# A change to a kernel

A Trainium2 kernel in raw Bass. Each change is traced through the code before it is run; then its result is given, and at the end why.

## The inputs

From the reference program:

~~~python
kernel_name = 'mk_hybrid_d1_jaxref_r8_02cb15'
~~~

The reference program's inputs, by name, type and shape:

~~~text
L0_attn_a_x: float32 [2, 1024, 256]
L0_attn_a_w_qkv: float32 [256, 288]
L0_attn_a_b_qkv: float32 [288]
L0_attn_a_w_fc: float32 [256, 256]
L0_attn_a_b_fc: float32 [256]
L0_attn_b_Wq: float32 [256, 256]
L0_attn_b_Wk: float32 [256, 256]
L0_attn_b_Wv: float32 [256, 256]
L0_attn_b_Wo: float32 [256, 256]
L0_ffn_w12: float32 [8, 256, 256]
L0_ffn_w3: float32 [8, 256, 128]
L0_ffn_router_w: float32 [8, 256]
L0_ffn_expert_bias: float32 [8]
L0_ffn_sw1: float32 [1024, 256]
L0_ffn_sw2: float32 [1024, 256]
L0_ffn_sw3: float32 [256, 1024]
~~~

## The kernel

This version passes the check below. Parts that the changes do not touch are left out, as marked.

~~~python
from contextlib import ExitStack
import numpy as np
import concourse.bass as bass
from concourse import mybir
F32 = mybir.dt.float32
F32R = mybir.dt.float32r
BF16 = mybir.dt.bfloat16
U16 = mybir.dt.uint16
U32 = mybir.dt.uint32
ACT = mybir.ActivationFunctionType
ALU = mybir.AluOpType
AX = mybir.AxisListType
NB, N, E = 2, 1024, 256
H, D = 16, 16
P = 128
T = NB * N
TT = T // P
CH = 512
NCH = T // CH
TC = CH // P
KE = E // P
G = H // 4
STEPS = NB * G
QT = N // P
HALF = QT // 2
NEXP = 8
SHARED = 8
UNITS = SHARED + NEXP
FS = SHARED * NCH
RING = 3
# ... lines 31 to 36 stand in the diff
ROUTE_BEHIND = {0: (0, 1), 1: (2, 3), 2: (4, 5), 6: (6,), 7: (7,)}
FIND_BEHIND = {3: (0, 1), 4: (2, 3), 5: (4, 5)}
FIND = 9
EXPERT_BEHIND = {4: 6, 6: 7}
COMBINE_BEHIND = {e: 2 for e in range(19, 32)}
WIDTH = 3 * E
ROUTE = 2 * TT + 32
EPS = 1e-5
NEG = -1e30
ROWS = 96
ALIBI = 6
# ... lines 48 to 50 left out
SBANKS = 3
KM_BANKS = (0, 1, 2)
SU_BANKS = (3, 6, 7)
def score_units():
    units = []
    for qt in range(QT):
        if qt >= HALF:
            units += [(qt, 0, j, 1, CH, False) for j in range(4)]
        width = P * (qt % HALF + 1)
        share = min(4, CH // width)
        units += [(qt, qt // HALF, j, share, width, True) for j in range(0, 4, share)]
    return units
SU = score_units()
NSU = len(SU) + 1
QUADS = [(kt, part) for kt in range(QT) for part in range(kt // HALF, 2)]
PIECES = 4 * len(QUADS)
LAST_QUAD = (QUADS.index((HALF - 1, 0)), QUADS.index((QT - 1, 1)))
def queries(q):
    kt, part = QUADS[q]
    return max(CH * part, P * kt), CH * (part + 1)
def last_quad(S, q):
    kt, part = QUADS[q]
    same = [n for n, (k, a) in enumerate(QUADS) if a == part and k % 2 == kt % 2]
    at = same.index(q)
    n = len(QUADS) * S + same[at - 1] - (len(QUADS) if at == 0 else 0)
    return n if n >= 0 else None
def units_behind_pieces(lead):
    work = np.array([queries(n // 4)[1] - queries(n // 4)[0] + P for n in range(PIECES)], float)
    at = np.append(0, np.arange(STEPS)[:, None] + np.cumsum(work)[None, :] / work.sum())
    cost = np.array([share * width + P for _, _, _, share, width, _ in SU] + [4 * CH], float)
    through = np.cumsum(cost) / cost.sum()
    behind = [[] for _ in at]
    n = 0
    for s in range(1, STEPS):
# ... lines 85 to 90 left out
FC_BEHIND = {10 + 3 * t: t for t in range(QT)}
PV_LAG = 2
PV_BEHIND = 1
INVERT_AT, DIVIDE_AT = (3, 21), (14, 34)
QKV = [[("kv", 0), ("q", 0), ("q", 1)],
       [("q", 0), ("q", 1), ("k", 0), ("k", 1), ("v", 0), ("v", 1)]]
SPLIT = [3, 4]
PBUFS = 6
def qkv_index(l, c, m):
    return (l and NCH * len(QKV[0])) + len(QKV[l]) * c + m
def split_index(l, c, m):
    return (l and NCH * SPLIT[0]) + SPLIT[l] * c + m
def turns(l, s):
    return (l and len(range(s % SBANKS, STEPS, SBANKS))), s // SBANKS + 1
def wait(eng, sem, count):
    if not isinstance(count, int) or count > 0:
        eng.wait_ge(sem, count)
def split_product(pe, out, terms):
    for n, (lh, ll, rh, rl) in enumerate(terms):
        pe.matmul(out, lh, rh, start=n == 0, stop=False)
        pe.matmul(out, ll, rh, start=False, stop=False)
        last = pe.matmul(out, lh, rl, start=False, stop=n == len(terms) - 1)
    return last
def program(nc, x, w_a, b_a, fc_a, b_fc, w_b, fc_b, w_units, router, ebias, iota, consts, slopes, krows, out):
    x_v = x.rearrange("b (t p) e -> p (b t) e", p=P)
    out_v = out.rearrange("b (t p) e -> p (b t) e", p=P)
    w_a_v = w_a.rearrange("(k p) m -> p k m", p=P)
    w_b_v = w_b.rearrange("(k p) m -> p k m", p=P)
    router_v = router.rearrange("(k p) m -> p k m", p=P)
    q_parts = [nc.dram_tensor(f"q_parts{l}", (NB, 3, D, H, N), BF16).ap() for l in range(2)]
    inverses = nc.dram_tensor("inverses", (2 * STEPS, 2, 4, CH), F32).ap()
    k_parts = [nc.dram_tensor(f"k_parts{l}", (NB, 3, D, (1, H)[l], N), BF16).ap() for l in range(2)]
    rows = nc.dram_tensor("rows", (T, E), F32).ap()
    outs = nc.dram_tensor("outs", (SLOTS, E), F32).ap()
    rows_v = rows.rearrange("(t p) e -> p t e", p=P)
    outs_v = outs.rearrange("(i a p) e -> i p a e", a=2, p=P)
    with ExitStack() as ctx:
        def sb(name, shape, dt):
            return ctx.enter_context(nc.sbuf_tensor(name, shape, dt))
        def sem(name):
            return ctx.enter_context(nc.semaphore(name))
        xs = sb("xs", [P, TT, E], F32)
        st = sb("st", [P, TT, 6], F32)
        mv = sb("mv", [P, TT, 2], F32)
        ve = sb("ve", [P, TT], F32)
# ... lines 136 to 146 stand in the diff
        bias_fc = sb("bias_fc", [P, E], F32)
        rt_h, rt_l = (sb(f"rt_{n}", [P, KE, P], F32R) for n in "hl")
        ebb = sb("ebb", [P, NEXP], F32)
        steps_in = sb("steps_in", [P, NEXP + TT + 2 * SPAIRS + P + 1], F32)
        iota8, tile_starts, tile_nos = steps_in[:, 0:NEXP], steps_in[:, NEXP:NEXP + TT], steps_in[:, NEXP + TT:NEXP + TT + 2 * SPAIRS]
        columns, own_row = steps_in[:, NEXP + TT + 2 * SPAIRS:-1], steps_in[:, -1:]
        share = sb("share", [P, 2, TT], F32)
        posf = sb("posf", [P, 2, TT], F32)
        pos = sb("pos", [P, 2, TT], U32)
        pos_part = sb("pos_part", [P, 2, 2 * TT], U32)
        pos_partf = sb("pos_partf", [P, 2, 2 * TT], F32)
        source_f = sb("source_f", [P, 2 * SPAIRS], F32)
        source = sb("source", [P, 2 * SPAIRS], U32)
        tail = sb("tail", [P, 2 * SPAIRS, NEXP], F32)
        owner = sb("owner", [P, 2, 2 * SPAIRS], F32)
        offset = sb("offset", [P, 2 * SPAIRS], U32)
        mc = sb("mc", [P, 2, 4, QT], F32)
        mab = sb("mab", [P, 2, 2, 4, HALF], F32)
        nmx = sb("nmx", [32, 2, 3, P], BF16)
        nmr = sb("nmr", [32, P], F32)
        sums = sb("sums", [32, 2, 2, CH // 8], F32)
        kb = 1024
        size = [32 * kb, 32 * kb, 48 * kb, 32 * kb, 8 * kb, 4 * kb, 6 * kb]
        base = [((nc.sbuf_base + 63) // 64) * 64]
        for n in size:
            base.append(base[-1] + n)
        ctx.enter_context(nc.sbuf_tensor("arena", [P, base[-1] - nc.sbuf_base], mybir.dt.uint8))
        def region(r, plan):
            at, found = base[r], []
            for name, shape, dt in plan:
                found.append(nc.alloc_sbuf_tensor_at(name, shape, dt, offset=at))
                at += int(np.prod(shape[1:])) * (2 if dt == BF16 else 4)
            assert at <= base[r] + size[r], (name, at - base[r])
            return found
        (pt,) = region(0, [("pt", [P, 2, 4, N], F32)])
        xt_h, xt_l = region(0, [(f"xt_{n}", [P, KE, T], F32R) for n in "hl"])
        ot, inv = region(1, [("ot", [P, G // 2, T], F32), ("inv", [P, 2, N], F32)])
        yb, yr, hml = region(1, [("yb", [P, 2, CH], F32), ("yr", [P, 2, CH], F32), ("hml", [P, PBUFS, 3, CH], BF16)])
        (wexp_raw,) = region(1, [("wexp_raw", [P, NEXP * WIDTH], F32)])
        (wexp_l,) = region(1, [("wexp_l", [P, NEXP * WIDTH], F32R)])
        at = base[1] + 24 * kb
# ... lines 188 to 195 left out
        qs, ks = region(2, [(f"{n}s", [P, SBANKS, 4, N], BF16) for n in "qk"])
        (wu,) = region(2, [("wu", [P, RING, 2, WIDTH], F32R)])
        (wu_raw,) = region(2, [("wu_raw", [P, RING, 2, WIDTH], F32)])
        hf, sg = (nc.alloc_sbuf_tensor_at(n, [P, 2, CH], F32, offset=base[2] + (18 + 4 * m) * kb)
                  for m, n in enumerate(("hf", "sg")))
        hh, hl = (nc.alloc_sbuf_tensor_at(n, [P, 2, CH], F32R, offset=base[2] + (26 + 4 * m) * kb)
                  for m, n in enumerate(("hh", "hl")))
        rows_out = nc.alloc_sbuf_tensor_at("rows_out", [P, 3, 2, E], F32, offset=base[2] + 34 * kb)
        in_tile = nc.alloc_sbuf_tensor_at("in_tile", [P, 2 * TT, P], BF16, offset=base[2] + 40 * kb)
        xn2 = nc.alloc_sbuf_tensor_at("xn2", [P, 2, TC, E], F32, offset=base[2] + 34 * kb)
        back = nc.alloc_sbuf_tensor_at("back", [P, GBUFS, E], F32, offset=base[2] + 34 * kb)
# ... lines 207 to 209 left out
        at_tile = nc.alloc_sbuf_tensor_at("at_tile", [P, 2 * TT, 2, 2 * SPAIRS], BF16, offset=base[3] + 24 * kb)
        is_tile = nc.alloc_sbuf_tensor_at("is_tile", [P, 2 * TT, 2 * SPAIRS], BF16, offset=base[3] + 29 * kb)
        sg8 = nc.alloc_sbuf_tensor_at("sg8", [NEXP, NCH, CH], F32, offset=base[3] + 24 * kb)
# ... lines 213 to 220 left out
        su_ps = [ctx.enter_context(nc.psum_tensor(f"su_ps{n}", [P, CH], F32)) for n in range(2)]
        bank = [st_ps[0][:, 0:CH], st_ps[0][:, CH:N], st_ps[1][:, 0:CH], st_ps[1][:, CH:N],
                o_ps[:, 0:CH], o_ps[:, CH:N], su_ps[0][:, :], su_ps[1][:, :]]
        x_in = [sem(f"x_in{c}") for c in range(NCH)]
        bias_in, router_in, inv_zeroed, bias_added = (sem(n) for n in ("bias_in", "router_in", "inv_zeroed", "bias_added"))
        const_in, wraw_in, wfc_in, unit_in = sem("const_in"), sem("wraw_in"), sem("wfc_in"), [sem(f"unit_in{n}") for n in range(RING)]
        const_ready, w_split, ones_set = sem("const_ready"), sem("w_split"), sem("ones_set")
        early_split, unit_high_done, unit_low_done, exp_split, exp_high_done, exp_low_done = (
            sem(n) for n in ("early_split", "unit_high_done", "unit_low_done", "exp_split", "exp_high_done", "exp_low_done"))
        wexp_in, vp_set = [sem(f"wexp_in{e}") for e in range(NEXP)], sem("vp_set")
        rows_kept, find_step, found, found_used, source_done = (
            sem(n) for n in ("rows_kept", "find_step", "found", "found_used", "source_done"))
        rank_done, rank_used, pos_done, owner_done = sem("rank_done"), sem("rank_used"), sem("pos_done"), sem("owner_done")
        rows_arrived, outs_out = [sem(f"rows_arrived{n}") for n in range(RPAIRS)], [sem(f"outs_out{n}") for n in range(3)]
        rtr_done, rxh_done, rxl_done, rup_done, rsilu_done, rh_done, rht_done, rhh_done, rhl_done, rdown_done, ry_done = (
            sem(n) for n in ("rtr_done", "rxh_done", "rxl_done", "rup_done", "rsilu_done", "rh_done", "rht_done",
                             "rhh_done", "rhl_done", "rdown_done", "ry_done"))
        back_in, combined, shared_added = [sem(f"back_in{n}") for n in range(GBUFS)], sem("combined"), sem("shared_added")
        ln_stats, ln_aggr, ln_var, ln_rstd, xn_done = (sem(n) for n in ("ln_stats", "ln_aggr", "ln_var", "ln_rstd", "xn_done"))
        tr_done, xth_done, xtl_done = sem("tr_done"), sem("xth_done"), sem("xtl_done")
        qkv_done, evac_done, vt_done, vc_done = sem("qkv_done"), sem("evac_done"), sem("vt_done"), sem("vc_done")
        high_done, rest_done, mid_done, parts_done = (sem(n) for n in ("high_done", "rest_done", "mid_done", "parts_done"))
        parts_out = [sem(f"parts_out{n}") for n in range(PBUFS)]
        stk_in = [sem(f"stk_in{n}") for n in range(SBANKS)]
        max_in = [sem(f"max_in{n}") for n in range(SBANKS)]
        keys_in = [sem("keys_in0"), sem("keys_in1")]
# ... lines 247 to 253 stand in the diff
            sem(n) for n in ("rt_done", "sig_done", "rtt_done", "rt_used", "rt_step"))
        g_ready, u_ready, silu_done, h_done, hh_done, hl_done, down_done = (
            sem(n) for n in ("g_ready", "u_ready", "silu_done", "h_done", "hh_done", "hl_done", "down_done"))
        out_sent = sem("out_sent")
        def step_no(l, s):
            return STEPS * l + s
        def stk_count(l, s):
            before, own = turns(l, s)
            return 16 * (TERMS * before + (TERMS, 2 * TERMS + 1)[l] * own)
        def max_count(l, s):
            before, own = turns(l, s)
# ... lines 265 to 271 left out
        def unit_turn(f, n):
            return divmod(2 * SHARED * f + n, RING)
        def place(e):
            pair, r = divmod(e, 2 * SHARED)
# ... lines 276 to 280 left out
        block = ctx.enter_context(nc.Block())
        @block.sync
        def _(sp):
            for c in range(NCH):
                sp.dma_start(xs[:, TC * c:TC * c + TC, :], x_v[:, TC * c:TC * c + TC, :]).then_inc(x_in[c], 16)
                if c == 0:
                    sp.dma_start(cst[:, :, :], consts).then_inc(const_in, 16)
# ... lines 288 to 295 left out
            def send_parts(l, c):
                for m in range(SPLIT[l]):
# ... lines 298 to 301 left out
                    b, late = divmod(c, NCH // NB)
                    dst = parts[l][b].rearrange("t d h n -> (d h) t n")
                    rows = D if kind == "kv" else P
                    sp.dma_start(dst[rows * mt:rows * mt + rows, :, CH * late:CH * late + CH],
                                 hml[0:rows, n % PBUFS, :, :]).then_inc(parts_out[n % PBUFS], 16)
            def load_stack(l, s):
                b, g = divmod(s, G)
                for term, (pq, pk) in enumerate(PRODUCTS):
                    rows = slice(D * term, D * term + D)
                    sp.dma_start(qs[rows, s, :, :], q_parts[l][b, pq, :, 4 * g:4 * g + 4, :]).then_inc(stk_in[s], 16)
                    if l:
                        sp.dma_start(ks[rows, s, :, :], k_parts[l][b, pk, :, 4 * g:4 * g + 4, :]).then_inc(stk_in[s], 16)
                if l:
                    sp.dma_start(qs[ROWS:ROWS + ALIBI, s, :, :].bitcast(U16),
                                 slopes[:, 4 * g:4 * g + 4, :]).then_inc(stk_in[s], 16)
            def load_key_rows():
                sp.dma_start(ks[ROWS:ROWS + ALIBI + 3, :, :, :].rearrange("p r j n -> p (r j) n").bitcast(U16),
                             krows.unsqueeze(1).to_broadcast([ALIBI + 3, 4 * SBANKS, N])).then_inc(keys_in[0], 16)
            def load_keys(b):
                for term, (_, pk) in enumerate(PRODUCTS):
                    sp.dma_start(ks[D * term:D * term + D, b, 0, :], k_parts[0][b, pk, :, 0, :]).then_inc(keys_in[b], 16)
                sp.dma_start(ks[ROWS:ROWS + 3, b, 0, :].bitcast(U16), krows[ALIBI:, :]).then_inc(keys_in[b], 16)
            def send_maxima(l, s):
                r, S = s % SBANKS, step_no(l, s)
                sp.wait_ge(nm_done, S + 1)
                for part in range(3):
                    row = ROWS + l * ALIBI + part
                    sp.dma_start(qs[row:row + 1, r, :, :], nmx[:, S % 2, part, :]).then_inc(max_in[r], 16)
            def gather_sums(S, part):
                sp.wait_ge(ou_done, 2 * S + part + 1)
                sp.dma_start(sums[:, 0, part, :], ou[D * (1 - S % 2):P:32, CH * part:CH * part + CH]).then_inc(sums_in, 16)
            def spread_inverses(S, part):
# ... lines 334 to 336 left out
                if S % STEPS == 0 and part == 0:
                    sp.wait_ge(inv_zeroed, S // STEPS + 1)
                for j in range(4):
                    row = 32 * j + D * (S % 2)
                    sp.dma_start(inv[row:row + D, S % 2, CH * part:CH * part + CH],
                                 inverses[S, part, j].partition_broadcast(D)).then_inc(inv_in, 16)
            def attention(l):
# ... lines 344 to 347 left out
                for b in range(NB):
# ... lines 349 to 356 left out
                    else:
                        for s in range(1, SBANKS):
# ... lines 359 to 363 left out
                for s in range(STEPS):
                    S = step_no(l, s)
# ... lines 366 to 371 left out
                    if s + 1 < STEPS:
                        send_maxima(l, s + 1)
                S = step_no(l, STEPS - 1)
                spread_inverses(S, 0)
                sp.wait_ge(st_ready, PIECES * STEPS * (l + 1))
# ... lines 377 to 420 left out
        @block.gpsimd
        def _(pool):
            pool.memset(mhalf[:, :], -0.5).then_inc(ones_set, 1)
            pool.memset(zero[:, :], 0.0).then_inc(ones_set, 1)
            def rstds(p, first=0, end=NCH):
                for c in range(first, end):
                    t = slice(TC * c, TC * c + TC)
                    pool.wait_ge(ln_aggr, TT * p + TC * (c + 1))
                    pool.tensor_scalar(ve[:, t], mv[:, t, 1], EPS, None, ALU.add).then_inc(ln_var, 1)
                    pool.wait_ge(ln_var, NCH * p + c + 1)
                    pool.tensor_tensor(rstd[:, t], ve[:, t], mhalf[:, :], ALU.pow).then_inc(ln_rstd, 1)
            def last_parts(l):
                for y in range(split_index(l, 0, 0), split_index(l, NCH, 0)):
                    pool.wait_ge(mid_done, y + 1)
                    pool.tensor_tensor(hml[:, y % PBUFS, 2, :], yr[:, y % 2, :], hml[:, y % PBUFS, 1, :], ALU.subtract).then_inc(parts_done, 1)
            def zero_inverses(l):
# ... lines 437 to 445 stand in the diff
                if n:
                    pool.wait_ge(wraw_in, 16 * (n + 1))
                    pool.tensor_copy(hi, wraw[:, :, 0:m]).then_inc(w_split, 1)
                pool.wait_ge(w_split, 2 * n + 1)
                pool.tensor_tensor(lo, wraw[:, :, 0:m], hi.bitcast(F32), ALU.subtract).then_inc(w_split, 1)
            def split_unit(f, n):
                turn, r = unit_turn(f, n)
                pool.wait_ge(unit_in[r], 16 * (turn + 1))
                pool.tensor_copy(wu[:, r, 0, :], wu_raw[:, r, 1, :]).then_inc(early_split, 1)
                pool.wait_ge(early_split, 2 * (RING * f + n) + 1)
                pool.tensor_tensor(wu[:, r, 1, :], wu_raw[:, r, 1, :], wu[:, r, 0, :].bitcast(F32), ALU.subtract).then_inc(early_split, 1)
            def split_expert(f, e):
                cols = slice(WIDTH * e, WIDTH * e + WIDTH)
                if e == 0:
                    pool.wait_ge(pv_done, len(QUADS) * STEPS * (f + 1))
# ... lines 461 to 464 left out
            def fetch_rows(f):
                pool.wait_ge(rows_kept, 16 * NCH * (f + 1))
                pool.wait_ge(source_done, f + 1)
                for i in range(SPAIRS):
                    n = SPAIRS * f + i
                    if i >= RPAIRS:
                        pool.wait_ge(rtr_done, n - RPAIRS + 1)
                    for a in range(2):
                        pool.indirect_dma_start(rows_in[:, n % RPAIRS, a, :], None, rows, bass.IndirectOffsetOnAxis(
                            ap=source[:, 2 * i + a:2 * i + a + 1], axis=0)).then_inc(rows_arrived[n % RPAIRS], 16)
            def gather(f):
                for b, count in enumerate(outs_count(SPAIRS * (f + 1))):
                    pool.wait_ge(outs_out[b], count)
                for n in range(2 * TT):
                    t, j = divmod(n, 2)
                    wait(pool, combined, 2 * TT * f + n - GBUFS + 1)
# ... lines 481 to 487 stand in the diff
                split_unit(f, 2)
                for e in range(POOL_EXPERTS):
                    split_expert(f, e)
                fetch_rows(f)
                gather(f)
            pool.wait_ge(ones_set, 2)
            rstds(0, 0, 1)
            split_weights(0, wp_h[:, :, 0:3 * P], wp_l[:, :, 0:3 * P], 3 * P)
            rstds(0, 1)
            last_parts(0)
# ... lines 498 to 511 stand in the diff
            def transpose_chunk(p, c):
                pe.wait_ge(xn_done, TT * p + TC * (c + 1))
                for k in range(KE):
                    out_b, before = tr_bank(p, c, k)
                    if before is not None:
                        pe.wait_ge(xtl_done, KE * NCH * p + before + 1)
                    for t in range(TC):
                        last = pe.transpose(out_b[:, P * t:P * t + P], normal_rows(p, c)[:, t, P * k:P * k + P], ident)
                    last.then_inc(tr_done, 1)
            def qkv(l):
                transpose_chunk(2 * l, 0)
# ... lines 523 to 526 left out
                for c in range(NCH):
                    pe.wait_ge(xtl_done, KE * (NCH * 2 * l + c + 1))
                    tok = slice(CH * c, CH * c + CH)
                    for m, (kind, mt) in enumerate(QKV[l]):
# ... lines 531 to 535 left out
                        if kind == "v":
                            for t in range(2):
                                tt = TC * c + 2 * mt + t
                                ts = slice(P * tt, P * tt + P)
                                last = split_product(pe, out_b[:, E * t:E * t + E], [
                                    (xt_h[:, k, ts], xt_l[:, k, ts], wp_h[:, k, 2 * E:], wp_l[:, k, 2 * E:]) for k in range(KE)])
                        else:
                            col = P * (m if l == 0 else {"q": 0, "k": 2}[kind] + mt)
                            last = split_product(pe, out_b, [
                                (wp_h[:, k, col:col + P], wp_l[:, k, col:col + P], xt_h[:, k, tok], xt_l[:, k, tok])
                                for k in range(KE)])
                        last.then_inc(qkv_done, 1)
                    if l == 0:
                        n = qkv_index(l, c, 0)
                        pe.wait_ge(evac_done, n + 1)
                        for t in range(TC):
                            last = pe.transpose(bank[4 + n % 4][:, 32 * t:32 * t + 32],
                                                yb[0:32, split_index(l, c, 0) % 2, P * t:P * t + P], ident[0:32, 0:32])
                        last.then_inc(vt_done, 1)
                    if c + 2 < NCH:
                        transpose_chunk(2 * l, c + 2)
            def key_stack(l, s):
                return (lambda j: ks[:, s // G, 0, :]) if l == 0 else (lambda j: ks[:, s % SBANKS, j, :])
            def query_major(l, s, u):
                qt, half, j0, share, width, diagonal = SU[u]
                n = NSU * step_no(l, s) + u
                if u == 0:
                    pe.wait_ge(stk_in[s % SBANKS], stk_count(l, s))
                    if l == 0 and s == G:
# ... lines 565 to 567 left out
                rows = ROWS + l * ALIBI
                for a in range(share):
                    c0 = a * width
                    last = pe.matmul(out_b[:, c0:c0 + width], qs[0:rows, s % SBANKS, j0 + a, P * qt:P * qt + P],
                                     key_stack(l, s)(j0 + a)[0:rows, CH * half:CH * half + width],
                                     start=True, stop=not diagonal)
                    if diagonal:
                        last = pe.matmul(out_b[:, c0 + width - P:c0 + width], identb, mask_q, start=False, stop=True)
                last.then_inc(su_ready, 1)
            def transpose_maxima(l, s):
                S = step_no(l, s)
                n = NSU * S + NSU - 1
                pe.wait_ge(mc_done, S + 1)
                pe.wait_ge(su_used, n - len(SU_BANKS) + 1)
                pe.transpose(bank[SU_BANKS[n % len(SU_BANKS)]][0:32, 0:P], mc[:, S % 2, :, :].rearrange("p j t -> p (j t)"), ident).then_inc(su_ready, 1)
            def key_major(l, s, q, j):
                n = PIECES * step_no(l, s) + 4 * q + j
                if q == 0 and j == 0:
                    pe.wait_ge(max_in[s % SBANKS], max_count(l, s))
                wait(pe, p_ready, n - len(KM_BANKS) + 1)
# ... lines 588 to 607 stand in the diff
                                     stop=kt == (QT if part else HALF) - 1)
                last.then_inc(pv_done, 1)
            def attention(l):
                pe.wait_ge(evac_done, qkv_index(l, NCH - 1, len(QKV[l]) - 1) + 1)
                if l == 0:
                    pe.wait_ge(vc_done, NCH)
                pe.wait_ge(keys_in[0], 16 * (TERMS + 1 + l))
                for u in range(NSU - 1):
                    query_major(l, 0, u)
                transpose_maxima(l, 0)
                for ahead, u in UNITS_BEFORE:
                    query_major(l, ahead, u)
                for n in range(PIECES * STEPS):
                    s, piece = divmod(n, PIECES)
                    q, j = divmod(piece, 4)
                    key_major(l, s, q, j)
                    if j == PV_BEHIND and n // 4 >= PV_LAG:
                        values(l, *divmod(n // 4 - PV_LAG, len(QUADS)))
# ... lines 626 to 630 left out
                    if s == STEPS - 1 and piece in FC_BEHIND:
                        output_projection(l, FC_BEHIND[piece])
                for q in range(len(QUADS) - PV_LAG, len(QUADS)):
                    values(l, STEPS - 1, q)
            def output_projection(l, tt):
                n, t = divmod(TT * l + tt, 2)
                if tt == 0:
                    pe.wait_ge(wfc_in, 16 * (l + 2))
                    pe.wait_ge(su_used, NSU * STEPS * (l + 1))
                if tt in (0, QT, QT + HALF):
                    pe.wait_ge(ot_done, 2 * STEPS * l + {0: 2 * G, QT: 2 * STEPS - 1, QT + HALF: 2 * STEPS}[tt])
                if t == 0 and tt >= 4:
                    pe.wait_ge(fc_added, n - 1)
                for i in range(G // 2):
                    last = pe.matmul(bank[6 + n % 2][:, E * t:E * t + E], ot[:, i, P * tt:P * tt + P], wfc[:, i, :],
                                     start=i == 0, stop=i == G // 2 - 1)
                if t:
                    last.then_inc(fc_done, 1)
            def route(f, c):
                if c == 0:
                    pe.wait_ge(w_split, 4)
                    pe.wait_ge(ou_done, 2 * STEPS * (f + 1))
# ... lines 653 to 655 left out
                tok = slice(CH * c, CH * c + CH)
                split_product(pe, bank[4 + c], [(rt_h[:, k, :], rt_l[:, k, :], xt_h[:, k, tok], xt_l[:, k, tok])
                                                for k in range(KE)]).then_inc(rt_done, 1)
            def transpose_scores(f, c):
                pe.wait_ge(sig_done, NCH * f + c + 1)
                for t in range(TC):
                    last = pe.transpose(bank[4 + c][:, NEXP * t:NEXP * t + NEXP], sg8[:, c, P * t:P * t + P], ident[0:NEXP, 0:NEXP])
                last.then_inc(rtt_done, 1)
            def between(l):
                p = 2 * l + 1
                for c in range(2):
                    transpose_chunk(p, c)
                    output_projection(l, QT + 2 * c)
                    output_projection(l, QT + 2 * c + 1)
# ... lines 670 to 673 left out
                for tt in range(QT + HALF, TT):
# ... lines 675 to 681 left out
            def up(f, e):
                s = FS * f + e
                u, c = place(e)
                _, r = unit_turn(f, e // 2)
                tok = slice(CH * c, CH * c + CH)
# ... lines 687 to 703 left out
            def down(f, e):
                s = FS * f + e
                u, c = place(e)
                _, r = unit_turn(f, e // 2)
# ... lines 708 to 714 left out
                for t in range(TC):
# ... lines 716 to 719 left out
                    for n, (left, right) in enumerate(terms):
                        last = pe.matmul(out_b, left, right, start=u == 0 and n == 0 and t % 2 == 0,
                                         stop=u == SHARED - 1 and n == 2, skip_group_check=True)
                last.then_inc(down_done, 1)
            def count_ranks(f):
# ... lines 725 to 727 left out
                pe.matmul(bank[2][:, 0:TT * NEXP], before_it, taken, start=True, stop=True)
                pe.matmul(bank[2][:, TT * NEXP:2 * TT * NEXP], all_ones, taken, start=True, stop=True).then_inc(rank_done, 1)
            def find_sources(f):
                pe.wait_ge(find_step, FIND * f + 8)
                wait(pe, h_done, FS * f + 6)
                for n in range(2 * TT):
                    last = pe.matmul(bank[2][:, 0:4 * SPAIRS], in_tile[:, n, :], at_tile[:, n, :, :].rearrange("p a h -> p (a h)"),
                                     start=n == 0, stop=n == 2 * TT - 1)
                last.then_inc(found, 1)
            def routed(f):
                at = {}
                def turn_rows(i):
# ... lines 740 to 745 left out
                    for a in range(2):
                        for k in range(KE):
                            last = pe.transpose(bank[n % 2][:, 2 * P * k + P * a:2 * P * k + P * a + P],
                                                rows_in[:, n % RPAIRS, a, P * k:P * k + P], ident)
                    last.then_inc(rtr_done, 1)
                def up_rows(i):
# ... lines 752 to 760 left out
                    for a in range(2):
                        ts = slice(P * a, P * a + P)
                        w = at[2 * i + a]
                        last = split_product(pe, bank[2 + n % 2][:, E * a:E * a + E], [
                            (rx_h[:, n % 2, k, ts], rx_l[:, n % 2, k, ts], wexp_h[:, bass.ds(w + E * k, E)], wexp_l[:, bass.ds(w + E * k, E)])
                            for k in range(KE)])
                    last.then_inc(rup_done, 1)
                def turn_hidden(i):
# ... lines 769 to 774 left out
                    for a in range(2):
                        last = pe.transpose(bank[4 + n % 2][:, P * a:P * a + P], rh[:, n % 2, a, :], ident)
                    last.then_inc(rht_done, 1)
                def down_rows(i):
# ... lines 779 to 784 left out
                    for a in range(2):
                        ts = slice(P * a, P * a + P)
                        w = at.pop(2 * i + a)
                        last = split_product(pe, bank[6 + n % 2][:, E * a:E * a + E], [
                            (rh_h[:, n % 2, ts], rh_l[:, n % 2, ts], wexp_h[:, bass.ds(w + 2 * E, E)], wexp_l[:, bass.ds(w + 2 * E, E)])])
                    last.then_inc(rdown_done, 1)
# ... lines 791 to 816 left out
            pe.wait_ge(const_ready, 3)
# ... lines 818 to 823 left out
        @block.scalar
        def _(act):
            def x_hi(p, c):
                for k in range(KE):
                    n = KE * (NCH * p + c) + k
                    act.wait_ge(tr_done, n + 1)
                    act.copy(xt_h[:, k, CH * c:CH * c + CH], tr_bank(p, c, k)[0]).then_inc(xth_done, 1)
            def qkv(l):
                x_hi(2 * l, 0)
                x_hi(2 * l, 1)
                for c in range(NCH):
                    for m, (kind, mt) in enumerate(QKV[l]):
# ... lines 836 to 838 left out
                        if kind == "v":
# ... lines 840 to 842 left out
                            for t in range(2):
                                for odd in range(2):
                                    dst = vp[:, tt + t, :, D * odd:D * odd + D].rearrange("p (g o j) d -> p g o j d", o=2, j=4)
                                    last = act.copy(dst[:, :, odd, :, :],
                                                    values[:, t, :, odd, :].rearrange("p g (j d) -> p g j d", d=D))
                            last.then_inc(evac_done, 1)
# ... lines 849 to 859 left out
            def load_stack(l, s, term):
                b, g = divmod(s, G)
                r = s % SBANKS
                rows = slice(D * term, D * term + D)
                pq, pk = PRODUCTS[term]
                if term == 0:
                    act.wait_ge(st_ready, PIECES * (step_no(l, s - SBANKS) + 1))
                act.dma_start(qs[rows, r, :, :], q_parts[l][b, pq, :, 4 * g:4 * g + 4, :]).then_inc(stk_in[r], 16)
                if l:
                    act.dma_start(ks[rows, r, :, :], k_parts[l][b, pk, :, 4 * g:4 * g + 4, :]).then_inc(stk_in[r], 16)
                if l and term == 0:
                    act.dma_start(qs[ROWS:ROWS + ALIBI, r, :, :].bitcast(U16),
                                  slopes[:, 4 * g:4 * g + 4, :]).then_inc(stk_in[r], 16)
            def attention(l):
                def take_output(S, part):
                    act.wait_ge(pv_done, len(QUADS) * S + 1 + LAST_QUAD[part])
                    wait(act, ot_done, 2 * S + part - 1)
                    act.copy(ou[:, CH * part:CH * part + CH], o_ps[:, CH * part:CH * part + CH]).then_inc(ou_done, 1)
                for s in range(STEPS):
                    S = step_no(l, s)
                    for n in range(PIECES):
                        q, j = divmod(n, 4)
                        kt, part = QUADS[q]
                        lo, hi = queries(q)
                        i = PIECES * S + n
                        act.wait_ge(st_ready, i + 1)
                        if last_quad(S, q) is not None:
                            act.wait_ge(pv_done, last_quad(S, q) + 1)
                        act.activation(pt[:, kt % 2, j, lo:hi], bank[KM_BANKS[i % len(KM_BANKS)]][:, lo - CH * part:hi - CH * part], ACT.Exp,
                                       scale=1 / np.sqrt(D)).then_inc(p_ready, 1)
                        if 1 <= s < STEPS - 2 and n in LOAD_BEHIND:
# ... lines 891 to 895 left out
                take_output(step_no(l, STEPS - 1), 1)
            def route(f, first, end):
                for c in range(first, end):
                    act.wait_ge(rt_done, NCH * f + c + 1)
                    act.activation(sg8[:, c, :], bank[4 + c][0:NEXP, :], ACT.Sigmoid).then_inc(sig_done, 1)
            def hidden(f, e):
# ... lines 902 to 907 left out
                act.copy(hh[:, e % 2, :], hf[:, e % 2, :]).then_inc(hh_done, 1)
            def routed(f):
                def rows_high(i):
# ... lines 911 to 913 left out
                    act.copy(rx_h[:, n % 2, :, :].rearrange("p k m -> p (k m)"), bank[n % 2]).then_inc(rxh_done, 1)
# ... lines 915 to 920 left out
                def hidden_high(i):
# ... lines 922 to 924 left out
                    act.copy(rh_h[:, n % 2, :], bank[4 + n % 2][:, 0:2 * P]).then_inc(rhh_done, 1)
                def take_rows(i):
# ... lines 927 to 929 left out
                    act.copy(rows_out[:, n % 3, :, :].rearrange("p a e -> p (a e)"), bank[6 + n % 2]).then_inc(ry_done, 1)
# ... lines 931 to 945 left out
            def unit_high(f, n):
                turn, r = unit_turn(f, n)
                act.wait_ge(unit_in[r], 16 * (turn + 1))
                act.copy(wu[:, r, 0, :], wu_raw[:, r, 1, :]).then_inc(unit_high_done, 1)
            def expert_high(f, e):
                cols = slice(WIDTH * e, WIDTH * e + WIDTH)
                act.wait_ge(wexp_in[e], 16 * (f + 1))
                act.copy(wexp_h[:, cols], wexp_raw[:, cols]).then_inc(exp_high_done, 1)
# ... lines 954 to 956 left out
                    expert_high(f, EXPERT_BEHIND[e])
                if e % 2 and RING <= (e + 3) // 2 < 2 * SHARED:
                    unit_high(f, (e + 3) // 2)
            def feed_forward(f):
                for e in range(2 * SHARED):
                    unit_item(f, e)
                routed(f)
                for e in range(2 * SHARED, FS):
                    unit_item(f, e)
            act.wait_ge(ones_set, 2)
# ... lines 967 to 973 stand in the diff
            act.copy(wp_h[:, :, 0:3 * P], wraw[:, :, 0:3 * P]).then_inc(w_split, 1)
            act.wait_ge(bias_in, 16)
            for l in range(2):
                qkv(l)
                attention(l)
                for c in range(3):
                    x_hi(2 * l + 1, c)
                route(l, 0, 2)
                x_hi(2 * l + 1, 3)
                route(l, 2, NCH)
                feed_forward(l)
        @block.vector
        def _(dve):
# ... lines 987 to 1007 left out
            def lows(p, c):
                for k in range(KE):
                    n = KE * (NCH * p + c) + k
                    dve.wait_ge(xth_done, n + 1)
                    dve.tensor_tensor(xt_l[:, k, CH * c:CH * c + CH], tr_bank(p, c, k)[0],
                                      xt_h[:, k, CH * c:CH * c + CH].bitcast(F32), ALU.subtract).then_inc(xtl_done, 1)
# ... lines 1014 to 1050 left out
            def maximum(l, s, u):
                qt, half, j0, share, width, _ = SU[u]
                S = step_no(l, s)
# ... lines 1054 to 1061 left out
            def maxima_parts(l, s):
                S = step_no(l, s)
# ... lines 1064 to 1066 left out
                dve.tensor_tensor(mc[:, a, :, HALF:QT], mab[:, a, 0, :, :], mab[:, a, 1, :, :], ALU.max).then_inc(mc_done, 1)
# ... lines 1068 to 1079 left out
            def divide(l, s, part):
                b, g = divmod(s, G)
                n0 = N * b + CH * part
                half = slice(CH * part, CH * part + CH)
                dve.wait_ge(inv_in, 64 * (2 * step_no(l, s) + part + 1))
                own = ot[:, g // 2, n0:n0 + CH]
                if g % 2 == 0:
                    dve.tensor_tensor(own, ou[:, half], inv[:, 0, half], ALU.mult).then_inc(ot_done, 1)
                else:
                    n = 2 * (STEPS // 2 * l + s // 2) + part
                    dve.tensor_tensor(ou[:, half], ou[:, half], inv[:, 1, half], ALU.mult).then_inc(odd_done, 1)
                    dve.wait_ge(odd_done, n + 1)
                    dve.tensor_tensor(own, own, ou[:, half], ALU.add).then_inc(ot_done, 1)
            def attention(l):
# ... lines 1094 to 1096 left out
                for s in range(STEPS):
                    if s + 1 < STEPS:
                        for u in range(NSU - 1):
                            for part in range(2):
                                if s and u == INVERT_AT[part]:
                                    invert(step_no(l, s - 1), part)
# ... lines 1103 to 1106 left out
                invert(step_no(l, STEPS - 2), 0)
                divide(l, STEPS - 2, 0)
                invert(step_no(l, STEPS - 2), 1)
# ... lines 1110 to 1116 left out
            def between(l):
# ... lines 1118 to 1121 left out
                divide(l, STEPS - 2, 1)
# ... lines 1123 to 1127 left out
                invert(step_no(l, STEPS - 1), 0)
                divide(l, STEPS - 1, 0)
                lows(p, 0)
                add_projection(l, 4)
                invert(step_no(l, STEPS - 1), 1)
# ... lines 1133 to 1136 left out
                divide(l, STEPS - 1, 1)
# ... lines 1138 to 1146 left out
            def route(f, stage):
# ... lines 1148 to 1176 left out
                if stage == 3:
# ... lines 1178 to 1181 left out
                    dve.tensor_tensor_scan(cum[:, :, :].rearrange("p e t -> p (e t)"), all_ones, filled[:, :, :].rearrange("p e t -> p (e t)"),
# ... lines 1183 to 1189 left out
                if stage == 4:
# ... lines 1191 to 1194 left out
                    dve.tensor_tensor_scan(few[:, 3, :], all_ones[:, 0:NEXP], few[:, 2, :], 0.0, ALU.mult, ALU.add).then_inc(rt_step, 1)
# ... lines 1196 to 1203 left out
                if stage == 5:
# ... lines 1205 to 1212 left out
                    dve.tensor_tensor(tail[:, :, :], tile_nos.unsqueeze(2).to_broadcast([P, 2 * SPAIRS, NEXP]),
                                      few[:, 3, :].unsqueeze(1).to_broadcast([P, 2 * SPAIRS, NEXP]), ALU.is_ge).then_inc(rt_step, 1)
# ... lines 1215 to 1246 left out
            def find(f, stage):
# ... lines 1248 to 1261 left out
                if stage == 2:
                    dve.wait_ge(find_step, done + 4)
                    dve.tensor_scalar(at_tile[:, :, 0, :], is_tile[:, :, :], own_row, None, ALU.mult).then_inc(find_step, 1)
                    for j in range(2):
                        half = slice(TT * j, TT * j + TT)
                        last = dve.tensor_tensor(at_tile[:, half, 1, :], is_tile[:, half, :],
                                                 tile_nos[:, 0:TT].unsqueeze(2).to_broadcast([P, TT, 2 * SPAIRS]), ALU.mult)
                    last.then_inc(find_step, 1)
                if stage in (3, 4):
                    if stage == 3:
                        dve.wait_ge(rows_kept, 16 * NCH * (f + 1))
                    for n in range(TT * (stage - 3), TT * (stage - 2), TT // 2):
                        part = [P, TT // 2, P]
                        last = dve.tensor_tensor(in_tile[:, n:n + TT // 2, :], columns.unsqueeze(1).to_broadcast(part),
                                                 low[:, n:n + TT // 2].unsqueeze(2).to_broadcast(part), ALU.is_equal)
                    last.then_inc(find_step, 1)
# ... lines 1278 to 1285 left out
            def unit_low(f, n):
                _, r = unit_turn(f, n)
# ... lines 1288 to 1303 left out
            def add_shared(f, c):
                pair, r = divmod(c, 2)
# ... lines 1306 to 1308 left out
                for half in range(2):
                    t = TC * c + 2 * half
                    rows = xs[:, t:t + 2, :].rearrange("p t e -> p (t e)")
                    dve.tensor_tensor(rows, bank[4 + 2 * r + half], rows, ALU.add).then_inc(shared_added, 1)
            def combine(f, n):
                t, j = divmod(n, 2)
# ... lines 1315 to 1347 left out
            def feed_forward(f):
# ... lines 1349 to 1354 left out
                for e in range(2 * SHARED, FS):
                    unit_item(f, e)
                    for _ in range(COMBINE_BEHIND.get(e, 0)):
# ... lines 1358 to 1372 left out
            for l in range(2):
                qkv(l)
                attention(l)
                between(l)
                feed_forward(l)
def parts_of(a):
    found = []
    for _ in range(3):
        bits = a.astype(np.float32).view(np.uint32) & 0xFFFF0000
        found.append((bits >> 16).astype(np.uint16))
        a = a - bits.view(np.float32)
# ... lines 1384 to 1395 stand in the diff
    n = np.arange(N, dtype=np.float32)
    high = parts_of(np.floor(n / 8) * 8)[0]
    low = parts_of(n % 8)[0]
    one = parts_of(np.ones(N, np.float32))[0]
    krows = np.stack([high] * 3 + [low] * 3 + [one] * 3)
    counts = np.concatenate([np.arange(NEXP), P * np.arange(TT), np.arange(2 * SPAIRS), np.arange(P)]).astype(np.float32)
    iota = np.concatenate([np.broadcast_to(counts, (P, len(counts))), p[:, None].astype(np.float32)], 1)
    return c, slopes, krows, iota
def kernel(**inputs):
    import concourse.bacc as bacc
    from concourse.bass_utils import run_bass_kernel_spmd
    def get(name):
        return np.asarray(inputs["L0_" + name])
# ... lines 1409 to 1411 left out
    w_a = np.concatenate([w_qkv[:, E:], w_qkv[:, :P - 2 * D], by_dim(w_qkv[:, :E])], 1)
    b_a = np.concatenate([b_qkv[E:], b_qkv[:P - 2 * D], by_dim(b_qkv[:E])]).reshape(3, P).T
    def fc_rows(w):
        return w.reshape(G // 2, 2, 4, D, E).transpose(2, 1, 3, 0, 4).reshape(P, G // 2, E)
    fc_a, fc_b = fc_rows(get("attn_a_w_fc")), fc_rows(get("attn_b_Wo").T)
    w_b = np.concatenate([by_dim(get("attn_b_Wq").T), by_dim(get("attn_b_Wk").T), get("attn_b_Wv").T], 1)
    router = np.zeros((E, P), np.float32)
    router[:, :NEXP] = get("ffn_router_w").T
    def unit_weights(gate, upw, down):
        def rows(w):
            return w.T.reshape(KE, P, P).transpose(1, 0, 2).reshape(P, E)
        return np.concatenate([rows(gate), rows(upw), down.T], 1)
    def expert_weights(w12, w3):
        return np.concatenate([w12.T.reshape(KE, P, E).transpose(1, 0, 2).reshape(P, KE * E), w3.T], 1)
# ... lines 1426 to 1429 left out
    arrays = {
        "x": get("attn_a_x"), "w_a": w_a, "b_a": b_a, "fc_a": fc_a, "b_fc": get("attn_a_b_fc"), "w_b": w_b, "fc_b": fc_b,
        "w_units": np.stack(units), "router": router, "ebias": get("ffn_expert_bias"), "iota": iota,
# ... lines 1433 to 1435 left out
    arrays = {f"{k}_dram": np.ascontiguousarray(v) for k, v in arrays.items()}
# ... lines 1437 to 1441 left out
~~~

## The check

Each version is built for the chip and then run in the instruction-level simulator with its race detector on. The run must end, and the outputs must be finite and agree with the reference within bounds. A version can fail by a data race, a semaphore race, a deadlock, NaN or inf, wrong values, a read of memory that it has not written, or a refusal by the build. The simulator fills memory that was never written with NaN and refuses most reads of bytes that still belong to an earlier tile.

## Change 1, to the kernel above

~~~diff
--- before.py
+++ after.py
@@ -31,6 +31,7 @@
 SPAIRS = (2 * T // P + NEXP) // 2
 SLOTS = 2 * SPAIRS * P
 GBUFS = 8
+ROOTS_AT = 5
 RPAIRS = 4
 POOL_EXPERTS = 6
 LATE = 2 * SHARED - RING
@@ -136,11 +137,11 @@
         rstd = sb("rstd", [P, TT], F32)
         zero = sb("zero", [P, 1], F32)
         mhalf = sb("mhalf", [P, TC], F32)
-        cst = sb("cst", [P, 5, P], F32)
-        before_it, all_ones = cst[:, 3, :], cst[:, 4, :]
+        cst = sb("cst", [P, 4, P], F32)
+        before_it, all_ones = cst[:, 2, :], cst[:, 3, :]
         ident = cst[:, 0, :]
-        cstb = sb("cstb", [P, 3, P], BF16)
-        identb, mask_q, mask_k = cstb[:, 0, :], cstb[:, 1, :], cstb[:, 2, :]
+        cstb = sb("cstb", [P, 2, P], BF16)
+        identb, mask_q = cstb[:, 0, :], cstb[:, 1, :]
         bias_a = sb("bias_a", [P, 3], F32)
         wp_h, wp_l = (sb(f"wp_{n}", [P, KE, 768], F32R) for n in "hl")
         wfc = sb("wfc", [P, G // 2, E], F32)
@@ -247,7 +248,7 @@
         su_ready, su_used, mc_done, nm_step, nm_done = (sem(n) for n in ("su_ready", "su_used", "mc_done", "nm_step", "nm_done"))
         st_ready, p_ready, pv_done, ou_done, inv_done, ot_done = (
             sem(n) for n in ("st_ready", "p_ready", "pv_done", "ou_done", "inv_done", "ot_done"))
-        odd_done = sem("odd_done")
+        odd_done, masked = sem("odd_done"), sem("masked")
         sums_in, inv_out, inv_in = sem("sums_in"), sem("inv_out"), sem("inv_in")
         fc_done, fc_added = sem("fc_done"), sem("fc_added")
         rt_done, sig_done, rtt_done, rt_used, rt_step = (
@@ -437,9 +438,22 @@
                 for n in range(PBUFS):
                     pool.wait_ge(parts_out[n], batch_parts_out(l, NB - 1, n))
                 pool.memset(inv[:, :, :], 0.0).then_inc(inv_zeroed, 1)
-            def add_bias():
+            def mask_exponentials(l, s):
+                S = step_no(l, s)
+                for q in range(len(QUADS)):
+                    kt, _ = QUADS[q]
+                    lo, _ = queries(q)
+                    if lo == P * kt:
+                        block = pt[:, kt % 2, :, lo:lo + P]
+                        pool.wait_ge(p_ready, PIECES * S + 4 * q + 4)
+                        pool.affine_select(block, block, [[0, 4], [1, P]], ALU.is_ge, 0.0, base=0, channel_multiplier=-1).then_inc(masked, 1)
+                        if S == 1:
+                            add_bias(2 * kt, 2 * kt + 2)
+                        if s == STEPS - 1 and kt == ROOTS_AT:
+                            rstds(2 * l + 1, 0, 1)
+            def add_bias(first, end):
                 pool.wait_ge(wfc_in, 32)
-                for t in range(TT):
+                for t in range(first, end):
                     pool.wait_ge(xn_done, t + 1)
                     pool.tensor_tensor(xs[:, t, :], xs[:, t, :], bias_fc[:, :], ALU.add).then_inc(bias_added, 1)
             def split_weights(n, hi, lo, m):
@@ -481,7 +495,7 @@
                     pool.indirect_dma_start(back[:, n % GBUFS, :], None, outs,
                                             bass.IndirectOffsetOnAxis(ap=pos[:, j, t:t + 1], axis=0)).then_inc(back_in[n % GBUFS], 16)
             def feed_forward(f):
-                rstds(2 * f + 1, 0, 2)
+                rstds(2 * f + 1, 1, 2)
                 split_unit(f, 0)
                 split_unit(f, 1)
                 rstds(2 * f + 1, 2)
@@ -498,14 +512,18 @@
             zero_inverses(0)
             split_weights(1, rt_h[:, :, :], rt_l[:, :, :], P)
             pool.wait_ge(qkv_done, NCH * len(QKV[0]))
+            mask_exponentials(0, 0)
             split_weights(2, wp_h[:, :, :], wp_l[:, :, :], 768)
-            add_bias()
+            for s in range(1, STEPS):
+                mask_exponentials(0, s)
             feed_forward(0)
             pool.wait_ge(rdown_done, SPAIRS)
             pool.memset(vp[:, :, :, :].rearrange("p t h d -> p (t h d)"), 1.0).then_inc(vp_set, 1)
             rstds(2)
             last_parts(1)
             zero_inverses(1)
+            for s in range(STEPS):
+                mask_exponentials(1, s)
             feed_forward(1)
         @block.tensor
         def _(pe):
@@ -588,20 +606,18 @@
                 rows = ROWS + l * ALIBI + 3
                 kt, part = QUADS[q]
                 lo, hi = queries(q)
-                diagonal = lo == P * kt
-                last = pe.matmul(bank[KM_BANKS[n % len(KM_BANKS)]][:, lo - CH * part:hi - CH * part], key_stack(l, s)(j)[0:rows, P * kt:P * kt + P],
-                                 qs[0:rows, s % SBANKS, j, lo:hi], start=True, stop=not diagonal)
-                if diagonal:
-                    last = pe.matmul(bank[KM_BANKS[n % len(KM_BANKS)]][:, lo - CH * part:lo - CH * part + P], identb, mask_k, start=False, stop=True)
-                last.then_inc(st_ready, 1)
+                pe.matmul(bank[KM_BANKS[n % len(KM_BANKS)]][:, lo - CH * part:hi - CH * part], key_stack(l, s)(j)[0:rows, P * kt:P * kt + P],
+                          qs[0:rows, s % SBANKS, j, lo:hi], start=True, stop=True).then_inc(st_ready, 1)
             def values(l, s, q):
                 S = step_no(l, s)
                 b, g = divmod(s, G)
                 kt, part = QUADS[q]
                 if kt == 0:
                     wait(pe, ou_done, 2 * S - 1 + part)
+                lo, hi = queries(q)
+                if lo == P * kt:
+                    pe.wait_ge(masked, QT * S + kt + 1)
                 pe.wait_ge(p_ready, PIECES * S + 4 * q + 4)
-                lo, hi = queries(q)
                 for j in range(4):
                     last = pe.matmul(o_ps[32 * j:32 * j + 32, lo:hi], vp[:, QT * b + kt, 4 * g + j if l else 4 * (g % 2), :],
                                      pt[:, kt % 2, j, lo:hi], start=kt == 0,
@@ -967,7 +983,7 @@
             act.activation(vp[:, :, :, :].rearrange("p t h d -> p (t h d)"), mhalf[:, 0:1].to_broadcast([P, TT * H * 32]),
                            ACT.Identity, scale=-2.0).then_inc(ones_set, 1)
             act.wait_ge(const_in, 16)
-            act.copy(cstb[:, :, :], cst[:, 0:3, :]).then_inc(const_ready, 1)
+            act.copy(cstb[:, :, :], cst[:, 0:2, :]).then_inc(const_ready, 1)
             act.wait_ge(const_ready, 1)
             act.copy(mc[:, 0, 0, 0:1], cst[:, 0, 0:1]).then_inc(const_ready, 2)
             act.wait_ge(wraw_in, 16)
@@ -1384,12 +1400,11 @@
     return found
 def shape_constants():
     p = np.arange(P)
-    c = np.zeros((P, 5, P), np.float32)
+    c = np.zeros((P, 4, P), np.float32)
     c[p, 0, p] = 1
     c[:, 1, :] = np.where(p[None, :] > p[:, None], NEG, 0)
-    c[:, 2, :] = np.where(p[:, None] > p[None, :], NEG, 0)
-    c[:, 3, :] = p[:, None] < p[None, :]
-    c[:, 4, :] = 1
+    c[:, 2, :] = p[:, None] < p[None, :]
+    c[:, 3, :] = 1
     slope = (0.5 ** (np.arange(1, H + 1, dtype=np.float32) * 8.0 / H)).astype(np.float32)
     s = np.stack(parts_of(4 * slope) * 2)
     slopes = np.ascontiguousarray(np.broadcast_to(s[:, :, None], (ALIBI, H, N)))
~~~

### Trace

**Step 1. The hunks.**
- Constants: `ROOTS_AT = 5` is added.
- `cst` goes from 5 planes to 4 and `cstb` from 3 to 2. `before_it, all_ones` become planes 2 and 3, and `mask_k` disappears.
- A semaphore `masked` is added.
- `mask_exponentials(l, s)` on GpSimd is an in-place `affine_select` on diagonal blocks of `pt`. It also calls `add_bias(first, end)` in parts, and `rstds(2l+1, 0, 1)`.
- `feed_forward` starts `rstds` at chunk 1.
- The GpSimd main sequence calls the mask in all 16 steps.
- `key_major` loses the mask matmul. `values` gains a wait on `masked`.
- The ScalarE copy into `cstb` and the host's `shape_constants` are renumbered.

**Step 2. Constants.** Who fills the renumbered planes? The host writes plane 0 identity, plane 1 the query-major mask, plane 2 `p[:, None] < p[None, :]` and plane 3 ones. `sp.dma_start(cst[:, :, :], consts)` brings all four. `act.copy(cstb[:, :, :], cst[:, 0:2, :])` has matching `[P, 2, P]` shapes. `mask_q` stays plane 1. The declaration of the DRAM tensor is left out. The printed renumbering agrees.

**Step 3. Which quads are masked, and the count.** `QUADS` has (0,0),(0,1),(1,0),(1,1),(2,0),(2,1),(3,0),(3,1),(4,1),(5,1),(6,1),(7,1): 12 quads, 48 pieces. `lo == P * kt` holds for (0,0),(1,0),(2,0),(3,0) and (4,1)…(7,1); (0,1) has lo 512 against 0. That is 8 per step in ascending kt, so `QT * S + kt + 1` gives 1…8 at S=0, 65 at S=8, kt=0, and 128 at S=15, kt=7. These are the same increments.

**Step 4. The predicate.** The kept set is free index i minus partition p ≥ 0, with keys on partitions and queries along the free dimension. The removed mask was `p[:, None] > p[None, :]`, key above query. The causal sense agrees. The pattern `[[0, 4], [1, P]]` matches the block `[P, 4, 128]`. The operand is SBUF float32, and GpSimd touches no PSUM. The local name `block` hides the outer one only inside this function.

**Step 5. Ordering on `pt`.** Could GpSimd race ScalarE or TensorE? GpSimd waits for `p_ready, PIECES * S + 4 * q + 4`, after all four exponentials of the quad. `pe.wait_ge(masked, ...)` precedes the matmuls that read the block, and off-diagonal quads keep only `p_ready`. ScalarE rewrites the same parity after `pv_done, last_quad(S, q) + 1`; that matmul has waited for the mask. Successive masks touch different column blocks. When `xt_h` reuses region 0, its transposes follow `values` on TensorE. The order is closed.

**Step 6. Can GpSimd stall the chain?** In S=0 the eight masks come before `split_weights(2, …)`. Its load gate on Sync is left out; nothing printed makes it depend on a later mask. At S=1, `add_bias(2 * kt, 2 * kt + 2)` covers tiles 0–15 once; `xn_done` of pass 0 was complete before layer 0's QKV finished.

At the last step kt=5 is quad 9, and GpSimd then waits for `ln_aggr` at TT·p+4 before masks 6 and 7. Projections of tiles 0–3 are issued behind pieces 10, 13, 16 and 19. `values` of quad 10 would be issued only after the loop over the pieces, since `PV_LAG` is 2. VectorE's statistics for chunk 0 come before `lows(p, 0)`, and the printed `invert` and `divide` of S=7, part 0 need only quad 6. The exact place of the statistics is left out; no cycle shows in the printed lines. The remaining `rstds` calls continue with chunks 1, then 2 and 3, so `ln_var` and `ln_rstd` keep their counts.

**Step 7. The removed mask changes what Exp receives.** Formerly the diagonal future scores had -1e30 added and Exp gave 0. Now they reach `act.activation(pt[...], bank..., ACT.Exp, scale=1 / np.sqrt(D))` unmasked. Is their size bounded by the subtracted maximum? The maximum comes from `query_major`, which still adds `mask_q`, so it covers only keys at or before the query. A future key can exceed it.

In layer 0 the excess is only a difference of dot products. In layer 1 the stack also carries positional rows: `slopes` holds `4 * slope`, and `krows` holds the key position as `high` + `low`, both positive. After the scale 1/4 a future key's bias exceeds the query's by slope × (key − query).

**Step 8. Numbers for step 7.** `slope` for head 0 is 0.5^(8/16) = 0.7071; it is g=0, j=0, at S=8 and S=12. In a diagonal block key − query reaches 127: 0.7071 × 127 = 89.8. At 126 it is 89.1. Float32 overflows in exp above about 88.72. For query 0 and key 127 the exponent is 89.8 plus (q·k127 − q·k0)/4. Head 1 has slope 0.5 and 63.5, which is safe.

Each of the eight diagonal blocks in each of two batches has one pair at 127 and two at 126: 48 pairs. All would need dot products, after the scale 1/4, at least about 0.4 to 1.1 below the causal maximum to stay finite. With normalised inputs some pair very probably goes over, so `pt` receives +inf in layer 1. The Trainium skill describes +Inf handling on the input of Exp.

**Step 9. Does the select repair it in time?** `affine_select` replaces those places with `0.0`; if it selects and does not multiply, the PV product sees 0 and the outputs would be right. But ScalarE has already written inf into SBUF, and the check also forbids inf on the way. First encounter: S=8, quad 0, j=0.

**Step 10. Weighing.** Ordering, counts and mask sense close. The one fault found is overflow in unmasked future exponentials under the steepest positional slope, met at the start of layer 1. The remaining doubt is whether a transient inf that is later overwritten is seen, and how large the dot products are. The forecast is a failure on a non-finite value.

Verdict before the run: it produces NaN or inf (chance of passing: 36 in 100).

### Result

The version produced NaN or inf.

~~~text
NonfiniteError: dt.float32@st_ps0_set:[[1024, 128], [1, 512]]_acted has 7 nonfinite elements, 0.01068115234375%
~~~

## Trying a fix

Steps 7 and 8 found it. `st_ps0` at width 512 on a diagonal fits quad (0,0); S=8, j=0 reads its bank 0, and 7 of 65536 is 0.01068%. Head 0 of layer 1 needs its mask before Exp; `mask_q` as stationary operand supplies the transpose.

~~~diff
--- before.py
+++ after.py
@@ -607,6 +607,10 @@
                 kt, part = QUADS[q]
                 lo, hi = queries(q)
-                pe.matmul(bank[KM_BANKS[n % len(KM_BANKS)]][:, lo - CH * part:hi - CH * part], key_stack(l, s)(j)[0:rows, P * kt:P * kt + P],
-                          qs[0:rows, s % SBANKS, j, lo:hi], start=True, stop=True).then_inc(st_ready, 1)
+                steep = l == 1 and s % G == 0 and j == 0 and lo == P * kt
+                last = pe.matmul(bank[KM_BANKS[n % len(KM_BANKS)]][:, lo - CH * part:hi - CH * part], key_stack(l, s)(j)[0:rows, P * kt:P * kt + P],
+                                 qs[0:rows, s % SBANKS, j, lo:hi], start=True, stop=not steep)
+                if steep:
+                    last = pe.matmul(bank[KM_BANKS[n % len(KM_BANKS)]][:, lo - CH * part:lo - CH * part + P], mask_q, identb, start=False, stop=True)
+                last.then_inc(st_ready, 1)
             def values(l, s, q):
                 S = step_no(l, s)
~~~

`mask_q.T @ identb` holds -1e30 exactly where key exceeds query, so Exp gives 0 there and no plane is needed. `st_ready` still rises once per piece. Head 1 tops out at a bias of 63.5, about 25 below overflow, before the dot products; all other heads are flatter. The select still masks every head. What remains is a fault later in layer 1 or in the final comparison that the stop at Exp hid. Chance of passing: 82 in 100.

The patched version passed the check.

The patched version passes, so the overflow is gone and no later fault shows; it was not run on a chip. The patch cures the fault. It gives up part of the change: 16 of the 512 diagonal pieces, head 0 of layer 1 in both batches, again carry a mask matmul, and the select is redundant there. S=8 remains likely only, since the message names no step and S=12 also uses bank 0.

## Why change 1 failed

The check refuses a nonfinite result of `act.activation` at that instruction, even where a later select replaces it; that rule comes from the run. Before the change, `mask_k` added -1e30 to each future score of the diagonal blocks ahead of `ACT.Exp`, so the size of a future key never mattered. Chip harm is unclear: the code zeroes the block before `values` reads it, so the result there rests on the select replacing an inf.

The trace in hindsight. The forecast was right, and steps 7 and 8 decided it.

Step 5 has one false phrase, "that matmul has waited for the mask". ScalarE's predecessor for quads (2,1) and (4,1) is (0,1) and (2,1), and for (3,1) and (5,1) it is (1,1) and (3,1); these predecessors are unmasked and do not wait on `masked`. No mask applies to them, so its closure stands. The phrase "off-diagonal quads keep only `p_ready`" is too strong as well: quad (0,1) also keeps its wait on `ou_done`.

Step 8's 48 pairs recount correctly as 8 blocks × 2 batches × 3. One piece holds only 3 such pairs, so if the 7 elements are one such piece, at least 4 lie at distance 125 or less, helped by the dot products.

The failing result settles both doubts of step 10: a transient nonfinite value is seen, and the dot products do not prevent it. Steps 2 and 6 rested partly on left-out lines; the patched version keeps the renumbered planes and the order on GpSimd, and it passes.

To carry over. When a causal mask moves from before an exponential to after it, bound the unmasked exponents against the maximum actually subtracted. Include positional bias at the largest future distance in the block, per head.
